# A change to a kernel

A Trainium2 kernel in Tile for eight cores. Each change is traced through the code before it is run; then its result is given, and at the end why.

## The inputs

From the reference program:

~~~python
kernel_name = 'mk_sandwich_d1_jaxref_r4_7a4c79'
_drawn_inputs = setup_float32
def setup_float32(seed: int=0):
    np.random.seed(seed)
    _w = jnp.asarray
    def _L0_attn_setup():
        import jax, jax.numpy as jnp
        import numpy as np
        B, N, D = (8, 256, 256)
        H = 16
        HD = D // H
        key = jax.random.key(0)
        ks = jax.random.split(key, 5)
        s = 0.02
        return {'x': jax.random.normal(ks[0], (B, N, D), dtype=jnp.float32), 'w_attn': jax.random.normal(ks[1], (D, 3 * D), dtype=jnp.float32) * s, 'b_attn': jnp.zeros((3 * D,), dtype=jnp.float32), 'w_proj': jax.random.normal(ks[2], (D, D), dtype=jnp.float32) * s, 'b_proj': jnp.zeros((D,), dtype=jnp.float32)}
    _L0_attn_in = _L0_attn_setup()
    def _L0_ffn_setup():
        import jax, jax.numpy as jnp
        import numpy as np
        D_IN, D_HID = (256, 1024)
        def _ternary(key, shape):
            return jax.random.randint(key, shape, -1, 2).astype(jnp.float32)
        def _tlin(x, w, s):
            return jnp.einsum('bsi,oi->bso', x, w) * s
        key = jax.random.key(0)
        ks = jax.random.split(key, 12)
        inv = lambda fan: 1.0 / np.sqrt(fan).astype(np.float32)
        return {'x': jax.random.normal(ks[0], (4, 512, D_IN), dtype=jnp.float32), 'w1_w': _ternary(ks[1], (D_HID, D_IN)), 'w1_s': jax.random.uniform(ks[2], (D_HID,), dtype=jnp.float32) * inv(D_IN), 'w2_w': _ternary(ks[3], (D_HID, D_IN)), 'w2_s': jax.random.uniform(ks[4], (D_HID,), dtype=jnp.float32) * inv(D_IN), 'h1_w': _ternary(ks[5], (D_HID, D_HID)), 'h1_s': jax.random.uniform(ks[6], (D_HID,), dtype=jnp.float32) * inv(D_HID), 'h2_w': _ternary(ks[7], (D_HID, D_HID)), 'h2_s': jax.random.uniform(ks[8], (D_HID,), dtype=jnp.float32) * inv(D_HID), 'w3_w': _ternary(ks[9], (D_IN, D_HID)), 'w3_s': jax.random.uniform(ks[10], (D_IN,), dtype=jnp.float32) * inv(D_HID)}
    _L0_ffn_in = _L0_ffn_setup()
    _d = {'L0_attn_x': _L0_attn_in['x'], 'L0_attn_w_attn': _L0_attn_in['w_attn'], 'L0_attn_b_attn': _L0_attn_in['b_attn'], 'L0_attn_w_proj': _L0_attn_in['w_proj'], 'L0_attn_b_proj': _L0_attn_in['b_proj'], 'L0_ffn_w1_w': _L0_ffn_in['w1_w'], 'L0_ffn_w1_s': _L0_ffn_in['w1_s'], 'L0_ffn_w2_w': _L0_ffn_in['w2_w'], 'L0_ffn_w2_s': _L0_ffn_in['w2_s'], 'L0_ffn_h1_w': _L0_ffn_in['h1_w'], 'L0_ffn_h1_s': _L0_ffn_in['h1_s'], 'L0_ffn_h2_w': _L0_ffn_in['h2_w'], 'L0_ffn_h2_s': _L0_ffn_in['h2_s'], 'L0_ffn_w3_w': _L0_ffn_in['w3_w'], 'L0_ffn_w3_s': _L0_ffn_in['w3_s']}
    _x0 = _d['L0_attn_x']
    _d['L0_attn_x'] = jax.random.normal(jax.random.fold_in(jax.random.key(0), 1), (1, 4096, 256), dtype=_x0.dtype)
    del _x0
    return _d
def setup_float32(seed=0):
    import zlib
    import numpy as np
    out = dict(_drawn_inputs(seed))
    spreads = {'L0_attn_b_attn': (0.0, 0.1), 'L0_attn_b_proj': (0.0, 0.1)}
    factors = {}
    for name, (base, spread) in spreads.items():
        noise = np.random.default_rng([zlib.crc32(name.encode()), seed]).standard_normal(out[name].shape)
        drawn = base * np.exp(spread * noise) if base else spread * noise
        out[name] = jnp.asarray(drawn.astype(out[name].dtype))
    for name, factor in factors.items():
        out[name] = (out[name] * factor).astype(out[name].dtype)
    return out
def setup_inputs():
    return {k: jnp.asarray(v).astype(jnp.bfloat16) for k, v in setup_float32(0).items()}
~~~

## The kernel

This version passes the check below.

~~~python
import numpy as np
import ml_dtypes
from contextlib import ExitStack
import concourse.bass as bass
from concourse import mybir
BF = mybir.dt.bfloat16
F32 = mybir.dt.float32
ACT = mybir.ActivationFunctionType
ALU = mybir.AluOpType
ENG = mybir.EngineType
CORES = ("core_a", "core_b", "hbm")
GROUPS = [list(range(8))]
D = 256
EPS = 1e-5
CHUNKS = [(0, 256), (256, 384), (384, 512)]
BUDGET = 2048
SAFE_SCORE = 60.0
SAFE_ROW = (SAFE_SCORE * 4.0 / 257.0) ** 2 / 16.0
END = "end"
HOLD = "hold"
LOCK = "lock"
def input_shard_spec():
    return {
        "L0_ffn_w1_w": (CORES, None),
        "L0_ffn_w2_w": (CORES, None),
        "L0_ffn_h1_w": (CORES, None),
        "L0_ffn_h2_w": (CORES, None),
        "L0_ffn_w3_w": (None, CORES),
        "L0_ffn_w1_s": (CORES,),
        "L0_ffn_w2_s": (CORES,),
        "L0_ffn_h1_s": (CORES,),
        "L0_ffn_h2_s": (CORES,),
    }
def _masks():
    k = np.arange(128)[:, None]
    jj = np.arange(16)[None, :]
    return np.stack([(k <= 8 * jj + r) for r in range(8)]).astype(ml_dtypes.bfloat16)
def _slack():
    return (8 * np.arange(128)[:, None] + 7 - np.arange(1032)[None, :]).astype(np.float32)
PACKED = (0,)
def _stream():
    out, cur, fill = [], [], 0
    for ci, (c0, c1) in enumerate(CHUNKS):
        d0, d1 = c0 // 16, c1 // 16
        kbs = [0] + list(range(max(d0, 1), d1)) + list(range(1, d0))
        total = sum(c1 - max(c0, 16 * kb) for kb in kbs)
        cap = 512 if ci in PACKED else -(-total // (-(-total // 512) * 16)) * 16
        for Q in range(4):
            if cur and ci not in PACKED:
                out.append((cur, fill))
                cur, fill = [], 0
            for kb in kbs:
                lo = max(c0, 16 * kb)
                if kb == 0 and cur and fill + c1 - c0 > cap:
                    out.append((cur, fill))
                    cur, fill = [], 0
                while lo < c1:
                    n = min(c1 - lo, cap - fill)
                    cur.append((ci, Q, kb, lo, n, fill, kb == 0 and lo == c0, kb == kbs[-1], kb == kbs[-1] and lo + n == c1))
                    fill += n
                    lo += n
                    if fill == cap:
                        out.append((cur, fill))
                        cur, fill = [], 0
    if cur:
        out.append((cur, fill))
    return out
def kernel(tc, ins, outs):
    nc = tc.nc
    x = ins["L0_attn_x"]
    out = outs[0]
    pid = nc.sync.partition_id()
    iddram = nc.inline_tensor(np.eye(128).astype(ml_dtypes.bfloat16), name="kident")
    mdram = nc.inline_tensor(_masks(), name="kmasks")
    bdram = nc.inline_tensor(np.kron(np.eye(8), np.ones((16, 16))).astype(ml_dtypes.bfloat16), name="kblk")
    fdram = nc.inline_tensor(_slack(), name="kslack")
    with ExitStack() as es:
        P1 = es.enter_context(tc.tile_pool(name="persist", bufs=1))
        PW = es.enter_context(tc.tile_pool(name="work", bufs=3))
        PP = es.enter_context(tc.tile_pool(name="probs", bufs=6))
        OP = es.enter_context(tc.tile_pool(name="psO", bufs=1, space=bass.MemoryType.PSUM))
        MP = es.enter_context(tc.tile_pool(name="psM", bufs=1, space=bass.MemoryType.PSUM))
        eS = ExitStack()
        SP = eS.enter_context(tc.tile_pool(name="psS", bufs=3, space=bass.MemoryType.PSUM))
        e0 = ExitStack()
        P0 = e0.enter_context(tc.tile_pool(name="early", bufs=1))
        def st(nm="s"):
            return SP.tile([128, 2, 512], F32, tag="s", name=nm)
        def mt(nm):
            return MP.tile([128, 512], F32, tag="m", name=nm)[:]
        def ot():
            return OP.tile([128, 512], F32, tag="po", name="po")
        xkv = P0.tile([128, 4, D], BF, name="xkv")
        nc.sync.dma_start(out=xkv[:], in_=x[0].rearrange("(c t p) d -> c p t d", c=8, p=128)[bass.ds(pid, 1)].rearrange("o p t d -> (o p) t d"))
        xq = P1.tile([128, 4, D], BF, name="xq")
        nc.sync.dma_start(out=xq[:], in_=x[0].rearrange("(t p r) d -> r p t d", r=8, p=128)[bass.ds(pid, 1)].rearrange("o p t d -> (o p) t d"))
        dmask = P1.tile([128, 16], BF, name="dmask")
        nc.sync.dma_start(out=dmask[:], in_=mdram[bass.ds(pid, 1)].rearrange("o p f -> (o p) f"))
        wa = P0.tile([128, 2, 768], BF, name="wa")
        nc.scalar.dma_start(out=wa[:], in_=ins["L0_attn_w_attn"][:, :].rearrange("(c p) f -> p c f", p=128))
        ba = P0.tile([1, 768], BF, name="ba")
        nc.scalar.dma_start(out=ba[:], in_=ins["L0_attn_b_attn"][:].unsqueeze(0))
        ident = P1.tile([128, 128], BF, name="ident")
        nc.scalar.dma_start(out=ident[:], in_=iddram[:, :])
        blk = P0.tile([128, 128], BF, name="blk")
        nc.scalar.dma_start(out=blk[:], in_=bdram[:, :])
        wraw = P0.tile([128, 2816], BF, name="wraw")
        nc.sync.dma_start(out=wraw[:, 0:256], in_=ins["L0_ffn_w1_w"][:, :])
        nc.sync.dma_start(out=wraw[:, 256:512], in_=ins["L0_ffn_w2_w"][:, :])
        nc.sync.dma_start(out=wraw[:, 512:1536], in_=ins["L0_ffn_h1_w"][:, :])
        nc.sync.dma_start(out=wraw[:, 1536:2560], in_=ins["L0_ffn_h2_w"][:, :])
        nc.sync.dma_start(out=wraw[:, 2560:2816].rearrange("p (a i) -> p a i", a=2), in_=ins["L0_ffn_w3_w"][:, :].rearrange("(a p) i -> p a i", p=128))
        wp = P1.tile([128, 4, D], BF, name="wp")
        scol = P0.tile([128, 6], BF, name="scol")
        scf = P0.tile([128, 6], F32, name="scf")
        diag = P0.tile([128, 6, 128], BF, name="diag")
        vaug = [P1.tile([128, 32, 8, 32], BF, name=f"vaug{o}") for o in range(2)]
        qT = P1.tile([128, 4, 512], BF, name="qT")
        kown = P0.tile([128, 4, 512], BF, name="kown")
        vown = P0.tile([128, 2, 4, 128], BF, name="vown")
        wown = P0.tile([128, 2816], BF, name="wown")
        kall = P1.tile([128, 4, 8, 512], BF, name="kall")
        vall = [P0.tile([128, 8, 512], BF, name=f"vall{o}") for o in range(2)]
        wall = P1.tile([128, 8, 2816], BF, name="wall")
        two_ones = float(np.array([0x3F803F80], np.uint32).view(np.float32)[0])
        ALL = slice(0, 128)
        def ln_stats(src_list, parts=None):
            n = len(src_list)
            parts = parts or [ALL] * n
            r = parts[0] if n == 1 else ALL
            st6 = PW.tile([128, n, 6], F32, tag="st6", name="st6")
            mv = PW.tile([128, n, 2], F32, tag="mv", name="mv")
            if any(p != r for p in parts):
                nc.vector.memset(mv[:], 1.0)
            for i, s in enumerate(src_list):
                nc.vector.bn_stats(st6[parts[i], i, :], s)
            for i, s in enumerate(src_list):
                nc.vector.bn_aggr(mv[parts[i], i, :], st6[parts[i], i, :])
            ve = PW.tile([128, n], F32, tag="ve", name="ve")
            nc.vector.tensor_scalar(ve[r], mv[r, :, 1], EPS, None, ALU.add)
            rs = PW.tile([128, n], F32, tag="rs", name="rs")
            nc.gpsimd.tensor_tensor(rs[r], ve[r], mhalf[r, 0:n], op=ALU.pow)
            return mv, rs
        def normalize(dst, src, mv, rs, t, eng=None, r=ALL):
            (eng or nc.vector).tensor_scalar(dst, src, mv[r, t, 0:1], rs[r, t:t + 1], ALU.subtract, ALU.mult)
        mhalf = P1.tile([128, 8], F32, name="mhalf")
        mxq = P1.tile([128, 2], F32, name="mxq")
        ones = P1.tile([1, 128], BF, name="ones")
        warm = P1.tile([128, 128], BF, name="warm")
        wqk = P0.tile([128, 2, 2, 16, 32], BF, name="wqk")
        brow = P0.tile([1, 2, 16, 32], BF, name="brow")
        bcol = P0.tile([128, 2, 4], F32, name="bcol")
        onec = P0.tile([128, 1], BF, name="onec")
        bq4 = P0.tile([128, 4], F32, name="bq4")
        flag = P0.tile([1, 1], mybir.dt.int32, name="flag")
        xT = {}
        def spin(n, late=False):
            if n == 0:
                return
            pw = ot()[:] if late else mt("spin")
            for _ in range(n):
                nc.tensor.matmul(pw[:, 0:128], lhsT=warm[:], rhs=warm[:], start=True, stop=True)
        xnt = {}
        def norm(nm, src, mv, rs):
            xnt[nm] = []
            for t in range(4):
                xn = PW.tile([128, D], BF, tag="xn", name="xn", bufs=4)
                normalize(xn[:], src[:, t, :], mv, rs, t)
                xnt[nm].append(xn)
        def trans(nm, h, eng):
            if h == 0:
                xT[nm] = P0.tile([128, 2, 512], BF, name="xT_" + nm)
            ps = st()
            pt = ps[:].rearrange("p a b -> p (a b)").bitcast(BF)
            for i in range(2):
                for c in range(2):
                    nc.tensor.transpose(pt[:, 256 * i + 128 * c:256 * i + 128 * c + 128], xnt[nm][2 * h + i][:, 128 * c:128 * c + 128], ident[:])
            o_ = xT[nm][:, :, 256 * h:256 * h + 256].rearrange("p c (i f) -> p i c f", i=2)
            i_ = pt[:, 0:512].rearrange("p (i c f) -> p i c f", i=2, c=2)
            if eng == "s":
                nc.scalar.copy(o_, i_)
            else:
                nc.vector.tensor_copy(o_, i_)
        def qk(which, nm, Q, dst, eng):
            ps = st()
            for h in range(2):
                for c in range(2):
                    nc.tensor.matmul(ps[:, 0, 256 * h:256 * h + 256], lhsT=wqk[:, which, c, 4 * Q:4 * Q + 4, :].rearrange("p h d -> p (h d)"), rhs=xT[nm][:, c, 256 * h:256 * h + 256], start=(c == 0), stop=(c == 1))
            b = bcol[:, which, Q:Q + 1]
            if which == 0 and eng == "v":
                nc.vector.tensor_scalar(dst, ps[:, 0, :], b, 0.25, ALU.add, ALU.mult)
            elif which == 0:
                nc.scalar.activation(dst, ps[:, 0, :], ACT.Identity, bias=bq4[:, Q:Q + 1], scale=0.25)
            elif eng == "v":
                nc.vector.tensor_scalar(dst, ps[:, 0, :], b, None, ALU.add)
            else:
                nc.scalar.activation(dst, ps[:, 0, :], ACT.Identity, bias=b)
        def vproj(tt):
            ps = st()
            for i in range(2):
                t = 2 * tt + i
                for c in range(2):
                    nc.tensor.matmul(ps[:, i, 0:256], lhsT=xT["kv"][:, c, 128 * t:128 * t + 128], rhs=wa[:, c, 512:768], start=(c == 0), stop=(c == 1))
            (nc.vector.tensor_copy if tt else nc.scalar.copy)(vown[:, :, 2 * tt:2 * tt + 2, :].rearrange("p o t f -> p t o f"), ps[:, :, 0:256].rearrange("p t (o f) -> p t o f", o=2))
        with tc.manual_schedule(engines={ENG.PE, ENG.Activation, ENG.DVE, ENG.Pool}):
            nc.vector.memset(warm[:], 0.0)
            nc.vector.memset(ones[:], 1.0)
            nc.vector.memset(mhalf[:], -0.5)
            nc.vector.memset(onec[:], 1.0)
            nc.vector.memset(brow[:], 0.0)
            nc.vector.memset(brow[:, 1, :, 16:17], 1.0)
            nc.gpsimd.memset(wqk[:], 0.0)
            for o in range(2):
                nc.gpsimd.memset(vaug[o][:].rearrange("p k h d -> p (k h) d")[:, :, 16:32].bitcast(F32), two_ones)
            spin(38)
            nc.scalar.copy(brow[:, :, :, 0:16], ba[:, 0:512].rearrange("p (t h d) -> p t h d", t=2, d=16))
            for c in range(2):
                nc.scalar.copy(wqk[:, :, c, :, 0:16], wa[:, c, 0:512].rearrange("p (t h d) -> p t h d", t=2, d=16))
            pg = ot()[:].rearrange("p (a b) -> p a b", a=2)
            for which in range(2):
                for o in range(2):
                    f0 = 256 * which + 128 * o
                    dst = pg[:, which, 128 * o:128 * o + 128]
                    for c in range(2):
                        nc.tensor.matmul(dst, lhsT=wa[:, c, f0:f0 + 128], rhs=wa[:, c, f0:f0 + 128], start=(c == 0), stop=False)
                    nc.tensor.matmul(dst, lhsT=ba[:, f0:f0 + 128], rhs=ba[:, f0:f0 + 128], start=False, stop=True)
            pb = st()
            for which in range(2):
                for Q in range(4):
                    nc.tensor.matmul(pb[:, 0, 4 * which + Q:4 * which + Q + 1], lhsT=brow[:, which, 4 * Q:4 * Q + 4, :].rearrange("p h d -> p (h d)"), rhs=ones[:, 0:1], start=True, stop=True)
            nc.scalar.copy(bcol[:].rearrange("p w q -> p (w q)"), pb[:, 0, 0:8])
            nc.scalar.mul(bq4[:], pb[:, 0, 0:4], 0.25)
            spin(18)
            mvk, rsk = ln_stats([xkv[:, t, :] for t in range(4)])
            mvq, rsq = ln_stats([xq[:, t, :] for t in range(4)])
            norm("kv", xkv, mvk, rsk)
            trans("kv", 0, "s")
            spin(6)
            trans("kv", 1, "s")
            spin(9)
            norm("q", xq, mvq, rsq)
            qk(1, "kv", 0, kown[:, 0, :], "s")
            gq = P0.tile([128, 256], F32, name="gq")
            nc.vector.tensor_tensor(gq[:].rearrange("p (o f) -> p o f", o=2), pg[:, 0, 0:256].rearrange("p (o f) -> p o f", o=2), blk[:].unsqueeze(1).broadcast_to([128, 2, 128]), op=ALU.mult)
            gg = P0.tile([128, 256], F32, name="gg")
            nc.vector.tensor_tensor(gg[:], gq[:], pg[:, 1, 0:256], op=ALU.mult)
            gr = P0.tile([128, 2], F32, name="gr")
            nc.vector.tensor_reduce(gr[:], gg[:].rearrange("p (o f) -> p o f", o=2), axis=mybir.AxisListType.X, op=ALU.add)
            okf = P0.tile([128, 2], BF, name="okf")
            nc.vector.tensor_scalar(okf[:], gr[:], SAFE_ROW, None, ALU.is_le)
            trans("q", 0, "s")
            vproj(0)
            trans("q", 1, "v")
            vproj(1)
            pf = st()
            for o in range(2):
                nc.tensor.matmul(pf[0:1, 0, 0:1], lhsT=okf[:, o:o + 1], rhs=onec[:], start=(o == 0), stop=(o == 1))
            nc.vector.tensor_copy(flag[:], pf[0:1, 0, 0:1])
            qk(0, "q", 0, qT[:, 0, :], "v")
            qk(1, "kv", 1, kown[:, 1, :], "v")
            qk(0, "q", 1, qT[:, 1, :], "s")
            qk(1, "kv", 2, kown[:, 2, :], "v")
            qk(0, "q", 2, qT[:, 2, :], "s")
            last_t = CHUNKS[-1][0] // 128
            nc.vector.tensor_copy(mxq[:, 0:1], mvq[:, last_t, 0:1])
            nc.vector.tensor_scalar(mxq[:, 1:2], mvq[:, last_t, 1:2], EPS, None, ALU.add)
            nsafe = nc.values_load(flag[0:1, 0:1], min_val=0, max_val=256)
            qk(1, "kv", 3, kown[:, 3, :], "v")
            qk(0, "q", 3, qT[:, 3, :], "s")
        order = [("k", 0), ("v", 0), ("k", 1), ("k", 2), ("v", 1), ("k", 3)]
        with tc.collective(replica_groups=GROUPS, shared_outs=[kall[:]] + [t[:] for t in vall], sems=6) as cc:
            for i, (nm, a) in enumerate(order):
                dst = kall[:, a] if nm == "k" else vall[a][:]
                src = kown[:, a, :] if nm == "k" else vown[:, a, :, :].rearrange("p a f -> p (a f)")
                cc.remote_dma_broadcast_einops(dst, src, remote_sem=cc.sems[i], repeat="R p f -> S p R f")
            for i, (nm, a) in enumerate(order):
                cc.wait_inc(cc.sems[i], 16, acquire=[kall[:, a] if nm == "k" else vall[a][:]])
        with tc.If(nsafe < 256, preferred_fallthrough_block=False):
            slack = wqk[:].rearrange("p a c h d -> p (a c h d)").bitcast(F32)
            pen = wown[:, 0:2048].bitcast(F32)
            sm = xT["kv"][:].rearrange("p c f -> p (c f)").bitcast(F32)
            mneg = xT["q"][:, 0, 0:128]
            mx = PW.tile([128, 8], F32, tag="mx", name="mx", bufs=1)
            mm1 = PW.tile([128, 1], F32, tag="mm1", name="mm1", bufs=1)
            rowm = PW.tile([128, 4], F32, tag="rowm", name="rowm", bufs=1)
            nc.vector.memset(rowm[:], 0.0)
            for p in range(4):
                nc.vector.memset(rowm[32 * p:32 * p + 32, p:p + 1], 1.0)
            qz = [xT["q"][:, 1, 128 * p:128 * p + 128] for p in range(4)]
            tcol = PW.tile([128, 4], F32, tag="tcol", name="tcol", bufs=1)
            nc.sync.dma_start(out=slack, in_=fdram[:, bass.ds(7 - pid, 1024)])
            for t in range(4):
                nc.vector.memset(tcol[:, t:t + 1], 1024.0 * t)
            nc.vector.memset(mneg, 0.0)
            qv = qT[:].rearrange("p q (t f) -> p (q t) f", t=4)
            with tc.For_i(0, 4, 1) as Q:
                with tc.For_i(0, 4, 1) as t:
                    qd = qv[:, bass.ds(4 * Q + t, 1), :].rearrange("p o f -> p (o f)")
                    for p in range(4):
                        nc.vector.tensor_scalar(qz[p], qd, rowm[:, p:p + 1], None, ALU.mult)
                    for g in range(4):
                        nc.vector.tensor_scalar(pen, slack, tcol[:, bass.ds(t, 1)], -1024.0 * g, ALU.add, ALU.add)
                        nc.vector.tensor_scalar(pen, pen, 0.0, 1e30, ALU.min, ALU.mult)
                        for p in range(4):
                            ps = st()
                            for i in range(2):
                                nc.tensor.matmul(ps[:, i, :], lhsT=qz[p], rhs=kall[:, bass.ds(Q, 1), 2 * g + i, :].rearrange("p o f -> p (o f)"), start=True, stop=True)
                            for i in range(2):
                                nc.vector.tensor_tensor(sm, ps[:, i, :], pen[:, 512 * i:512 * i + 512], op=ALU.add)
                                nc.vector.tensor_reduce(mx[:, 4 + i:5 + i], sm, axis=mybir.AxisListType.X, op=ALU.max)
                            if g == 0:
                                nc.vector.tensor_tensor(mx[:, p:p + 1], mx[:, 4:5], mx[:, 5:6], op=ALU.max)
                            else:
                                nc.vector.tensor_tensor(mx[:, 6:7], mx[:, 4:5], mx[:, 5:6], op=ALU.max)
                                nc.vector.tensor_tensor(mx[:, p:p + 1], mx[:, p:p + 1], mx[:, 6:7], op=ALU.max)
                    for p in range(4):
                        nc.vector.tensor_scalar(mneg[:, 32 * p + 16:32 * p + 17], mx[:, p:p + 1], -1.0, None, ALU.mult)
                    ps = st()
                    pt = ps[:].rearrange("p a b -> p (a b)").bitcast(BF)
                    nc.tensor.transpose(pt[:, 0:128], mneg, ident[:])
                    nc.vector.tensor_tensor(qd, qd, pt[:, 0:128], op=ALU.add)
        nc.gpsimd.memset(wp[:], 0.0)
        for p in range(4):
            nc.sync.dma_start(out=wp[32 * p:32 * p + 16, :, :], in_=ins["L0_attn_w_proj"][:, :].rearrange("(q p d) f -> p d q f", p=4, d=16)[p])
        nc.sync.dma_start(out=wp[16:17, 0, :], in_=ins["L0_attn_b_proj"][:].unsqueeze(0))
        bv = P0.tile([128, 4], BF, name="bv")
        nc.gpsimd.memset(bv[:], 0.0)
        for p in range(4):
            nc.sync.dma_start(out=bv[32 * p:32 * p + 16, :], in_=ins["L0_attn_b_attn"][512:768].rearrange("(q p d) -> p d q", p=4, d=16)[p], allow_slow_non_contiguous=True)
        nc.sync.dma_start(out=bv[16:17, 0:1], in_=onec[0:1, 0:1])
        brow2 = brow[:, 0].rearrange("p h d -> p (h d)").rearrange("p (i f) -> p i f", i=2)
        for i, nm in enumerate(["w1_s", "w2_s", "h1_s", "h2_s"]):
            nc.sync.dma_start(out=scol[:, i:i + 1], in_=ins["L0_ffn_" + nm][:].unsqueeze(1), allow_slow_non_contiguous=True)
        nc.sync.dma_start(out=scol[:, 4:6], in_=ins["L0_ffn_w3_s"][:].rearrange("(a p) -> p a", p=128), allow_slow_non_contiguous=True)
        def vcopy(o, r0, r1):
            nc.vector.tensor_copy(vaug[o][:, 4 * r0:4 * r1, :, 0:16], vall[o][:, r0:r1, :].rearrange("p r (t h d) -> p (r t) h d", h=8, d=16))
        def setup():
            nc.vector.tensor_copy(scf[:], scol[:])
            nc.vector.tensor_scalar(scf[:, 1:2], scf[:, 1:2], 0.5, None, ALU.mult)
            for i in range(6):
                nc.vector.tensor_scalar(diag[:, i, :], ident[:], scf[:, i:i + 1], None, ALU.mult)
            kind = [0] * 2 + [1] * 2 + [2] * 8 + [3] * 8 + [4, 5]
            for g in range(0, 22, 4):
                n = min(4, 22 - g)
                pt = mt("wt")
                for i in range(g, g + n):
                    nc.tensor.matmul(pt[:, 128 * (i - g):128 * (i - g) + 128], lhsT=wraw[:, 128 * i:128 * i + 128], rhs=diag[:, kind[i], :], start=True, stop=True)
                nc.vector.tensor_copy(wown[:, 128 * g:128 * g + 128 * n], pt[:, 0:128 * n])
                yield END
            for r in range(0, 4, 2):
                vcopy(1, r, r + 2)
                yield END
            for o in range(2):
                for r in (4, 6):
                    vcopy(o, r, r + 2)
                    yield END
            for c in range(2):
                h = slice(128 * c, 128 * c + 128)
                ps = mt("bp")
                for Q in range(4):
                    nc.tensor.matmul(ps[0:1, 0:128], lhsT=bv[:, Q:Q + 1], rhs=wp[:, Q, h], start=(Q == 0), stop=(Q == 3))
                nc.vector.tensor_copy(brow2[:, 0, h], ps[0:1, 0:128])
                nc.vector.tensor_tensor(brow2[:, 1, h], ps[0:1, 0:128], brow2[:, 0, h], op=ALU.subtract)
                if c == 0:
                    yield END
            for i in range(2):
                nc.sync.dma_start(out=wp[16 + i:17 + i, 0, :], in_=brow2[:, i, :])
        shuf = [16 + (i % 16) for i in range(32)]
        rows = [[(t, slice(max(c0, 128 * t) - 128 * t, min(c1, 128 * t + 128) - 128 * t)) for t in range(c0 // 128, -(-c1 // 128))] for c0, c1 in CHUNKS]
        x1s = [P1.tile([128, len(a), D], F32, name=f"x1_{i}") for i, a in enumerate(rows)]
        aT = [P1.tile([128, 4, c1 - c0], BF, name=f"aT{i}") for i, (c0, c1) in enumerate(CHUNKS)]
        ofins = [P1.tile([128, len(a), D], BF, name=f"ofin{i}") for i, a in enumerate(rows)]
        class Tl:
            pass
        def make_tiles():
            ts = []
            for pieces, w in _stream():
                for pp in range(2):
                    t = Tl()
                    t.pieces, t.w, t.pp = pieces, w, pp
                    ts.append(t)
            return ts
        po_of = {}
        later = []
        def emit_S(t):
            t.s = st()
            for (_, Q, kb, lo, n, off, *_) in t.pieces:
                for i in range(2):
                    p = 2 * t.pp + i
                    nc.tensor.matmul(
                        t.s[:, i, off:off + n],
                        lhsT=kall[32 * p:32 * p + 32, Q, kb // 4, 128 * (kb % 4):128 * (kb % 4) + 128],
                        rhs=qT[32 * p:32 * p + 32, Q, lo:lo + n],
                        start=True, stop=True, tile_position=(32 * p, 0))
        def emit_E(t):
            t.pr = PP.tile([128, 2, 512], BF, tag="pr", name="pr")
            nc.scalar.activation(t.pr[:, :, 0:t.w], t.s[:, :, 0:t.w], ACT.Exp)
            for (_, _, kb, lo, n, off, *_) in t.pieces:
                a, b = max(lo, 16 * kb), min(lo + n, 16 * kb + 16)
                if a < b:
                    v = t.pr[:, :, off + a - lo:off + b - lo]
                    nc.vector.tensor_tensor(v, v, dmask[:, a - 16 * kb:b - 16 * kb].unsqueeze(1).broadcast_to([128, 2, b - a]), op=ALU.mult)
        def finish_heads(ci, Q):
            w = CHUNKS[ci][1] - CHUNKS[ci][0]
            end = ci == len(CHUNKS) - 1 and Q == 3
            po = po_of[ci, Q]
            oc = po
            if not end:
                oc = PW.tile([128, 256], F32, tag="oc", name="oc", bufs=2)
                nc.vector.tensor_copy(oc[:, 0:w], po[:, 0:w])
            rb = PW.tile([128, 256], F32, tag="rb", name="rb", bufs=2)
            nc.vector.stream_shuffle(rb[:, 0:w], oc[:, 0:w], shuf)
            def scale(a, b):
                nc.vector.reciprocal(rb[:, a:b], rb[:, a:b])
                nc.vector.tensor_tensor(aT[ci][:, Q, a:b], oc[:, a:b], rb[:, a:b], op=ALU.mult)
            if end:
                scale(0, w)
            else:
                later.extend(lambda a=a: scale(a, min(a + 128, w)) for a in range(0, w, 128))
        def emit_PV(ta, t, pieces):
            for k, (ci, Q, kb, lo, n, off, first, kend, done_) in enumerate(pieces):
                c0 = CHUNKS[ci][0]
                if first:
                    po_of[ci, Q] = ot()
                for p in range(4):
                    nc.tensor.matmul(
                        po_of[ci, Q][32 * p:32 * p + 32, lo - c0:lo - c0 + n],
                        lhsT=vaug[Q // 2][:, kb, 4 * (Q % 2) + p, :],
                        rhs=(ta, t)[p // 2].pr[:, p % 2, off:off + n],
                        start=first, stop=done_, tile_position=(0, 32 * p))
                if done_:
                    finish_heads(ci, Q)
                    if Q == 3 and ci < len(CHUNKS) - 1:
                        queue.append([ci, ffn(ci, False), 0])
                    return pieces[k + 1:]
            return []
        def ffn(ci, last):
            c0, c1 = CHUNKS[ci]
            w = c1 - c0
            nt = len(rows[ci])
            x1, ofin = x1s[ci], ofins[ci]
            pr = [r for _, r in rows[ci]]
            xqr = [xq[r, t, :] for t, r in rows[ci]]
            cl = [slice(128 * t + r.start - c0, 128 * t + r.stop - c0) for t, r in rows[ci]]
            def bank(nm):
                return tb(nm, last) if last or tail else mt(nm)
            def mm(dst, lhsT, rhs, k, n, pos=None):
                nc.tensor.matmul(dst, lhsT=lhsT, rhs=rhs, start=(k == 0), stop=(k == n - 1), **({"tile_position": (0, pos)} if pos is not None else {}))
            def rowmm(dst, t, lhsT, rhs, k, n):
                mm(dst[pr[t], 256 * t:256 * t + 256], lhsT, rhs, k, n, None if pr[t] == ALL else pr[t].start)
            def copy_rows(dst, src, eng):
                full = [t for t in range(nt) if pr[t] == ALL]
                if full:
                    eng(dst[:, 0:len(full), :], src[:, 0:256 * len(full)].rearrange("p (t f) -> p t f", t=len(full)))
                for t in range(nt):
                    if pr[t] != ALL:
                        eng(dst[pr[t], t, :], src[pr[t], 256 * t:256 * t + 256])
            ysb = None if last else PL.tile([128, nt, D], F32, tag=f"z{ci}", name="ysb", bufs=1)
            if not last:
                for _ in range(nt + 1):
                    yield -2
            if not last:
                yield LOCK
            py = bank("py")
            for t in range(nt):
                for Q in range(4):
                    if last and Q == 3:
                        yield -4
                    yield 256
                    rowmm(py, t, aT[ci][:, Q, cl[t]], wp[:, Q, :], Q, 4)
            if last:
                ysb = py[:, 0:256 * nt].rearrange("p (t f) -> p t f", t=nt)
            else:
                copy_rows(ysb, py, nc.vector.tensor_copy)
                yield END
            mv, rs = ln_stats([ysb[pr[t], t, :] for t in range(nt)], pr)
            yield -6 if last else -2
            eng = nc.vector if last else nc.gpsimd
            for t in range(nt):
                yn = PW.tile([128, D], F32, tag="ynl" if last else "yn", name="yn", bufs=1 if last else 2)
                r = pr[t]
                if last:
                    sm = PW.tile([128, 4], F32, tag="smal", name="sm", bufs=1)
                    nc.vector.scalar_tensor_tensor(yn[r], ysb[r, t, :], mv[r, t, 0:1], xqr[t], ALU.subtract, ALU.mult, accum_out=sm[r, 0:1])
                    nc.vector.tensor_scalar(sm[r, 1:2], sm[r, 0:1], 2.0 / D, None, ALU.mult)
                    nc.vector.tensor_scalar(yn[r], ysb[r, t, :], mv[r, t, 0:1], None, ALU.subtract)
                    nc.vector.scalar_tensor_tensor(sm[r, 2:3], mv[r, t, 1:2], rs[r, t:t + 1], sm[r, 1:2], ALU.mult, ALU.add)
                    nc.vector.scalar_tensor_tensor(sm[r, 3:4], sm[r, 2:3], rs[r, t:t + 1], mxq[r, 1:2], ALU.mult, ALU.add)
                    nc.vector.tensor_scalar(sm[r, 3:4], sm[r, 3:4], EPS, None, ALU.max)
                    rs2 = PW.tile([128, 1], F32, tag="rs2", name="rs2", bufs=1)
                    nc.gpsimd.tensor_tensor(rs2[r], sm[r, 3:4], mhalf[r, 0:1], op=ALU.pow)
                    nc.vector.scalar_tensor_tensor(x1[r, t, :], yn[r], rs[r, t:t + 1], xqr[t], ALU.mult, ALU.add)
                else:
                    normalize(yn[r], ysb[r, t, :], mv, rs, t, eng, r)
                    eng.tensor_tensor(x1[r, t, :], yn[r], xqr[t], op=ALU.add)
            for _ in range(0 if last else nt):
                yield -2
            if last:
                mv, rs = mxq[:].unsqueeze(1), rs2
            else:
                mv, rs = ln_stats([x1[pr[t], t, :] for t in range(nt)], pr)
            yield -7 if last else -2
            x2T = PL.tile([128, 2, w], BF, name=f"x2T{ci}")
            xns = []
            for t in range(nt):
                xn = PW.tile([128, D], BF, tag="xn", name="xn", bufs=4)
                normalize(xn[pr[t]], x1[pr[t], t, :], mv, rs, t, eng, pr[t])
                xns.append(xn)
            if last:
                calm.append(True)
            if not last:
                yield -2
                yield -3
            if not last:
                yield LOCK
            pt = bank("pt").bitcast(BF)
            for t in range(nt):
                for c in range(2):
                    yield 128
                    nc.tensor.transpose(pt[:, w * c + cl[t].start:w * c + cl[t].stop], xns[t][pr[t], 128 * c:128 * c + 128], ident[pr[t], pr[t]])
            nc.vector.tensor_copy(x2T[:], pt[:, 0:2 * w].rearrange("p (c f) -> p c f", c=2))
            yield -1 if last else END
            if last:
                hts = [PP.tile([128, 8, w], BF, tag="pr", name=f"hl{i}") for i in range(3)]
            else:
                hts = [PL.tile([128, 8, w], BF, tag=f"h{ci}", bufs=3, name=f"h{ci}_{i}") for i in range(2)]
            h0 = hts[1]
            G = 256 // w
            if last:
                for R0 in range(0, 8, G):
                    pu = [bank("pu"), bank("pv")]
                    for i in range(2):
                        for r in range(G):
                            for c in range(2):
                                yield w
                                mm(pu[i][:, r * w:r * w + w], wall[:, R0 + r, 256 * i + 128 * c:256 * i + 128 * c + 128], x2T[:, c, :], c, 2)
                    u, u2 = [a[:, 0:G * w].rearrange("p (r f) -> p r f", r=G) for a in pu]
                    g = PW.tile([128, G, w], F32, tag="gg", name="g", bufs=2)
                    nc.scalar.activation(g[:], u, ACT.Tanh, scale=0.5)
                    v = PW.tile([128, G, w], BF, tag="vv", name="v", bufs=3)
                    nc.scalar.copy(v[:], u2)
                    gb = PW.tile([128, G, w], BF, tag="gb", name="gb", bufs=3)
                    nc.vector.scalar_tensor_tensor(gb[:], g[:], 1.0, u, ALU.add, ALU.mult)
                    if R0:
                        nc.vector.tensor_tensor(h0[:, R0 - G:R0, :], prev[0][:], prev[1][:], op=ALU.mult)
                    prev = (gb, v)
                nc.vector.tensor_tensor(h0[:, 8 - G:8, :], prev[0][:], prev[1][:], op=ALU.mult)
                yield -4
            else:
                g = hts[0]
                rpb = min(4, 512 // w)
                nr = rpb // 2
                pre = PL.tile([128, 8, 2, w], BF, name=f"pre{ci}")
                def tanh(R):
                    nc.scalar.activation(g[:, R:R + 2 * nr, :], pre[:, R:R + 2 * nr, 0, :], ACT.Tanh, scale=0.5)
                def gate(R):
                    v = slice(R, R + 2 * nr)
                    nc.vector.scalar_tensor_tensor(pre[:, v, 0, :], g[:, v, :], 1.0, pre[:, v, 0, :], ALU.add, ALU.mult)
                    nc.vector.tensor_tensor(h0[:, v, :], pre[:, v, 0, :], pre[:, v, 1, :], op=ALU.mult)
                for R0 in range(0, 8, nr):
                    if R0 >= 3 * nr and R0 // nr % 2:
                        tanh(R0 - 3 * nr)
                    if R0 >= 4 * nr and R0 // nr % 2 == 0:
                        gate(R0 - 4 * nr)
                    yield LOCK
                    pu = bank("pu")
                    for r in range(nr):
                        for i in range(2):
                            o = (2 * r + i) * w
                            for c in range(2):
                                yield w
                                mm(pu[:, o:o + w], wall[:, R0 + r, 256 * i + 128 * c:256 * i + 128 * c + 128], x2T[:, c, :], c, 2)
                    nc.vector.tensor_copy(pre[:, R0:R0 + nr, :, :].rearrange("p r i f -> p (r i f)"), pu[:, 0:2 * nr * w])
                    yield END
                gate(8 - 4 * nr)
                yield -2
                tanh(8 - 2 * nr)
                yield -2
                gate(8 - 2 * nr)
                yield -2
            src = h0
            for li in range(2):
                if last:
                    dst = hts[2 - 2 * li]
                    for R0 in range(0, 8, G):
                        ph = bank("ph")
                        for R in range(R0, R0 + G):
                            for k in range(8):
                                b = 512 + 1024 * li + 128 * k
                                yield w
                                mm(ph[:, w * (R - R0):w * (R - R0) + w], wall[:, R, b:b + 128], src[:, k, :], k, 8)
                        nc.scalar.activation(dst[:, R0:R0 + G, :], ph[:, 0:G * w].rearrange("p (r f) -> p r f", r=G), ACT.Gelu)
                        yield END
                else:
                    dst = PL.tile([128, 8, w], BF, tag=f"h{ci}", bufs=3, name=f"h{li + 1}_{ci}")
                    prh = pre[:].rearrange("p r i f -> p (r i f)").rearrange("p (l r f) -> p l r f", l=2, r=8)[:, li]
                    kept = 0
                    for R0 in range(0, 8, rpb):
                        yield LOCK
                        ph = bank("ph")
                        for r in range(rpb):
                            R = R0 + r
                            for k in range(8):
                                b = 512 + 1024 * li + 128 * k
                                yield w
                                mm(ph[:, r * w:r * w + w], wall[:, R, b:b + 128], src[:, k, :], k, 8)
                        if tail:
                            if kept:
                                nc.scalar.activation(dst[:, 0:kept], prh[:, 0:kept], ACT.Gelu)
                                kept = 0
                            nc.scalar.activation(dst[:, R0:R0 + rpb, :], ph[:, 0:rpb * w].rearrange("p (r f) -> p r f", r=rpb), ACT.Gelu)
                        else:
                            nc.vector.tensor_copy(prh[:, R0:R0 + rpb, :], ph[:, 0:rpb * w].rearrange("p (r f) -> p r f", r=rpb))
                            kept = R0 + rpb
                        yield END
                    if (ci, li) == (0, 1) and kept:
                        held.append((dst, prh))
                        while held:
                            yield HOLD
                    else:
                        both = len(held)
                        for d, p in held:
                            nc.scalar.activation(d[:], p, ACT.Gelu)
                        held.clear()
                        if kept:
                            nc.scalar.activation(dst[:], prh, ACT.Gelu)
                        yield -20 if both else -12 if kept else -7
                src = dst
            z = None if last else PL.tile([128, nt, D], F32, tag=f"z{ci}", name="z", bufs=1)
            if not last:
                yield LOCK
            pz = bank("pz") if last else mt("pz")
            for t in range(nt):
                for k in range(8):
                    yield 256
                    rowmm(pz, t, src[:, k, cl[t]], wall[:, k, 2560:2816], k, 8)
            if last:
                z = pz[:, 0:256 * nt].rearrange("p (t f) -> p t f", t=nt)
            else:
                copy_rows(z, pz, nc.scalar.copy if tail else nc.vector.tensor_copy)
                yield END
            mv, rs = ln_stats([z[pr[t], t, :] for t in range(nt)], pr)
            for t in range(nt):
                if not last:
                    yield -1
                while near and not calm and not last:
                    yield HOLD
                zn = PW.tile([128, D], F32, tag="ynl" if last else "yn", name="zn", bufs=1 if last else 2)
                r = pr[t]
                if last:
                    nc.vector.tensor_scalar(zn[r], z[r, t, :], mv[r, t, 0:1], None, ALU.subtract)
                    nc.vector.scalar_tensor_tensor(ofin[r, t, :], zn[r], rs[r, t:t + 1], x1[r, t, :], ALU.mult, ALU.add)
                else:
                    normalize(zn[r], z[r, t, :], mv, rs, t, eng, r)
                    eng.tensor_tensor(ofin[r, t, :], zn[r], x1[r, t, :], op=ALU.add)
            yield END
        def gather(ci):
            oall = PL.tile([128, 8, len(rows[ci]), D], BF, name=f"oall{ci}")
            if ci == len(CHUNKS) - 1:
                ((t, r),) = rows[ci]
                parts = [(a, a + 32, 0, 1) for a in range(r.start, r.stop, 32)]
            elif any(r != ALL for _, r in rows[ci]):
                parts = [(r.start, r.stop, i, i + 1) for i, (t, r) in enumerate(rows[ci])]
            else:
                parts = [(0, 128, 0, len(rows[ci]))]
            with tc.collective(replica_groups=GROUPS, shared_outs=[oall[min(p[0] for p in parts):max(p[1] for p in parts)]], sems=len(parts)) as cc:
                for i, (a, b, u, v) in enumerate(parts):
                    cc.remote_dma_broadcast_einops(oall[a:b, :, u:v, :].rearrange("p r t d -> p r (t d)"), ofins[ci][a:b, u:v, :].rearrange("p t d -> p (t d)"), remote_sem=cc.sems[i], repeat="R p f -> S p R f")
                for i, (a, b, u, v) in enumerate(parts):
                    cc.wait_inc(cc.sems[i], 16, acquire=[oall[a:b, :, u:v, :]])
            for i, (a, b, u, v) in enumerate(parts):
                for t in range(u, v):
                    (nc.scalar if i % 2 else nc.sync).dma_start(out=out[0].rearrange("(t p r) d -> t p r d", p=128, r=8)[rows[ci][t][0], a:b], in_=oall[a:b, :, t, :])
        tail = []
        turn = [0, 0]
        def tb(nm, last):
            turn[last] += 1
            return TP.tile([128, 512], F32, tag=f"t{(1 + turn[1]) % 6 if last else turn[0] % 2}", name=nm)[:]
        held = []
        calm = []
        near = []
        owner = [None]
        tiles = make_tiles()
        n = len(tiles)
        queue = [[None, setup(), 0]]
        done = []
        def advance(e, budget, pe):
            while True:
                if e[2] is LOCK:
                    if not pe:
                        return "blocked", budget
                    if owner[0] is not None:
                        return HOLD, budget
                    owner[0] = e
                    e[2] = 0
                elif e[2]:
                    if not pe:
                        return "blocked", budget
                    if budget < e[2]:
                        return "spent", budget
                    budget -= e[2]
                    e[2] = 0
                try:
                    r = next(e[1])
                except StopIteration:
                    done.append(e[0])
                    queue.remove(e)
                    return "done", budget
                if r is LOCK:
                    e[2] = LOCK
                    continue
                if r is END or r is HOLD:
                    if r is END and owner[0] is e:
                        owner[0] = None
                    return r, budget
                if r <= 0:
                    return -r, budget
                e[2] = r
        def keep_clock(n):
            if n:
                sp = mt("hold")
                for _ in range(n):
                    nc.tensor.matmul(sp, lhsT=warm[:], rhs=wall[:, 0, 0:512], start=True, stop=True)
        def run_bg(budget):
            pe, idle = True, 0
            for e in sorted(queue, key=lambda e: e is not owner[0]):
                r, budget = advance(e, budget, pe)
                if r in ("end", "spent"):
                    pe = False
                elif r == HOLD:
                    idle = max(idle, 2)
                elif r not in ("done", "blocked"):
                    idle = max(idle, r)
            if owner[0] is None and (pe or idle >= 7):
                keep_clock(min(idle, int(budget) // 512 if idle < 7 else idle + 3))
        def step(j):
            if j >= n - 6:
                near.append(True)
            emit_E(tiles[j])
            emit_E(tiles[j + 1])
            if j == 0:
                vcopy(0, 0, 2)
                vcopy(0, 2, 4)
            for f in later[:1]:
                f()
            del later[:1]
            if j + 2 < n:
                emit_S(tiles[j + 2])
                emit_S(tiles[j + 3])
            rest = []
            if j >= 2:
                rest = emit_PV(tiles[j - 2], tiles[j - 1], tiles[j - 1].pieces)
            if 4 <= j < n - 2:
                run_bg(BUDGET if j < n - 4 else BUDGET // 2)
            if rest:
                emit_PV(tiles[j - 2], tiles[j - 1], rest)
        MANUAL = {ENG.PE, ENG.Activation, ENG.DVE}
        j = 0
        with tc.manual_schedule(engines=MANUAL):
            emit_S(tiles[0])
            emit_S(tiles[1])
            while queue:
                step(j)
                j += 2
        with tc.collective(replica_groups=GROUPS, shared_outs=[wall[:]], sems=1) as cc:
            cc.remote_dma_broadcast_einops(wall[:], wown[:], remote_sem=cc.sems[0], repeat="R p f -> S p R f")
            cc.wait_inc(cc.sems[0], 16, acquire=[wall[:]])
        e0.close()
        PL = es.enter_context(tc.tile_pool(name="late", bufs=1, reuse_waits="tile"))
        with tc.manual_schedule(engines=MANUAL | {ENG.Pool}):
            while j < n:
                step(j)
                j += 2
            emit_PV(tiles[n - 2], tiles[n - 1], tiles[n - 1].pieces)
            eS.close()
            TP = es.enter_context(tc.tile_pool(name="psT", bufs=1, space=bass.MemoryType.PSUM, reuse_waits="tile"))
            tail.append(True)
            fill = list(queue)
            e = [len(CHUNKS) - 1, ffn(len(CHUNKS) - 1, True), 0]
            queue.append(e)
            while e in queue:
                r, _ = advance(e, 1e9, True)
                if r == "done":
                    break
                n512 = 0 if r == "end" else r
                left = 512 * n512
                pe = n512 > 0
                for f in fill:
                    while f in queue:
                        k, left = advance(f, left, pe)
                        if k != "end" or left < 512:
                            break
                spin(int(left) // 128, True)
            while queue:
                run_bg(1e9)
        for ci in range(len(CHUNKS)):
            gather(ci)
~~~

## The check

Each version is built for the chip and then run in the instruction-level simulator with its race detector on. The run must end, and the outputs must be finite and agree with the reference within bounds. A version can fail by a data race, a semaphore race, a deadlock, NaN or inf, wrong values, a read of memory that it has not written, or a refusal by the build. The simulator fills memory that was never written with NaN and refuses most reads of bytes that still belong to an earlier tile. Tile gives a tile its slot at its first write; tiles of one tag take their slots in the order in which the code first writes them, while other ready work may be reordered; a deadlock over slots is found when the kernel is built. The race detector takes semaphore waits and drains, with what follows from them, as order. Queue order serves between TensorE's matmuls and transposes, except in the row-tile case below; on another engine it does not order a compute instruction's write after an earlier compute instruction's read, whatever the distance. It also counts as data races, when nothing orders them, two engines on one PSUM bank and 32-partition quadrant, reads included; two matmuls from different row tiles of one tiling mode into one bank and quadrant; and two Pool instructions in which different Q7 cores both read or both write the same 16 partitions, the cores being counted from each operand's start partition. A wait on an engine's compute instruction covers its earlier compute instructions. Most reads of SBUF or PSUM bytes last written under another tensor's name are refused, padding included.

## Change 1, to the kernel above

~~~diff
--- before.py
+++ after.py
@@ -37,7 +37,7 @@
     return np.stack([(k <= 8 * jj + r) for r in range(8)]).astype(ml_dtypes.bfloat16)
 def _slack():
     return (8 * np.arange(128)[:, None] + 7 - np.arange(1032)[None, :]).astype(np.float32)
-PACKED = (0,)
+PACKED = (0,1)
 def _stream():
     out, cur, fill = [], [], 0
     for ci, (c0, c1) in enumerate(CHUNKS):
~~~

### Trace

1. The diff has one hunk: `PACKED = (0,)` becomes `(0,1)`. In `_stream()` it alters chunk 1's `cap` and stops the flush before each chunk 1 head group. Piece lists, `n`, the background step count, and through them the tags used by `tb` change. No shape, semaphore or pool changes.

2. Stream before. Chunk 0 has 2176 columns per Q. Q0 to Q2 give 13 entries, the last 384 wide because 384+256 > 512. Q3 gives 4 full entries and 128 over. Chunk 1 has 128+576+1920 = 2624 per Q, cap 448, 6 entries per Q. Chunk 2 has 3648, cap 464, 8 entries per Q. Total: 13+4+1+24+32 = 74, `n` = 148.

3. Stream after. Entry 17 keeps its 128 columns and takes chunk 1 Q0. Chunk 1 heads start at fills 128, 192, 256 and 320; each plus 128 fits, so kb 0 is never split. 128+4*2624 = 10624 = 20*512+384, entries 17 to 37. Chunk 2 flushes the 384. Total 70, `n` = 140.

4. Does the mixed entry break PV? `emit_PV` returns `pieces[k + 1:]` at `done_`, and `step` emits `rest` after `finish_heads` copied `po` to `oc`. kb 0 comes whole with `start=first`, covering all 128 columns before later blocks add. The diagonal mask uses a and b per piece. This closes, and width stays at most 512.

5. Is `aT` written in time? ffn(0) waits `nt + 1` = 3 steps and two `later` scales run in the next two; ffn(1) waits two steps for one scale. This closes.

6. Background timeline, in pair steps (j/2). `setup` ends at 15. ffn(0) enters at 18, as before: py 21, pt 28, gates 29 to 36, waits 37 to 39, h1 40 to 47 (four 4096-column groups, two steps each), `yield -12` at 48, h2 49 to 56, `held` at 57. ffn(1) enters at 38 (formerly 42) and stops at LOCK in either case; it gets py at 48, pt at 57, gates 58 to 61, waits 62 to 64, h1 from 65.

7. Where does the main loop stop? `4 <= j < n - 2` ends background work at step 68 now, with `BUDGET // 2` there (formerly 72). ffn(1) h1 needs 8192 columns; steps 65 to 68 give 3*2048+1024 = 7168. The tail therefore begins with ffn(1) owning a half-filled h1 group in `mt`, 1024 columns short, and ffn(0) in `while held`.

8. Could `held` hang for ever? With `tail` set, ffn(1) finishes h1, then `for d, p in held` and `held.clear()` run. ffn(0) is released. This closes.

9. Tail trips:
 - Trip 1: last returns 4, left 2048. ffn(0) HOLD; ffn(1) spends 1024, END, then clears `held` and yields -20.
 - Trip 2: last returns 6, left 3072. ffn(0) locks `mt("pz")` and spends 3072 of 4096; ffn(1) finds the lock taken.
 - Trip 3: last returns 7, left 3584. ffn(0) spends 1024 and ENDs; ffn(1) locks and starts h2 in `bank("ph")`. `turn[0]` = 1, tag t1. It spends 2560 of 4096, 20 of 32 matmuls.
 - Trip 4: last returns 1, left 512. ffn(1) issues 4 more, 24 of 32.

10. Which tags does the last ffn take? `(1 + turn[1]) % 6`: py t2, pt t3, then pu/pv t4, t5 at R0=0 and t0, t1 at R0=2. Its R0 loop yields only positive widths, paid from 1e9, so trip 5 runs all four R0 rounds before any fill.

11. Is t1 free at R0=2? Pool psT has `bufs=1`. The ffn(1) tile on t1 still has 8 matmuls and its Gelu read to come, all traced after trip 5's R0 rounds. PE is in `manual_schedule`, so its order is code order. The last ffn's first pv matmul waits for the release of the ffn(1) tile; that release needs matmuls behind it on the same PE queue. This is a cycle.

12. Does the old stream meet it? There, step 69 cleared `held`, 70 and 71 did ffn(0)'s pz, and step 72 put 1024 columns of h2's first group in `mt`. Trip 1 adds 2048; trip 2 finishes it and puts 2048 into t1; trip 3 finishes t1 and reads it. t1 is released before trip 5. The difference is the four lost steps.

13. Finding: the packing arithmetic and PV accumulation hold, so no wrong value is expected from them. The slot cycle on psT tag t1 is fixed by code order, and the slot check meets it at build before any simulation. Forecast: a deadlock.

Verdict before the run: it deadlocks (chance of passing: 4 in 100).

### Result

The version deadlocked.

~~~text
concourse.bass_interp.DeadlockException: Deadlock detected!
Tile pv_4783 (needed by I-4788, InstMatmult from kernel.py::448) is waiting for a slot of tag 't1' of pool 'psT' (bufs=1); all of that tag's slots are held by ph_4728.
If the tiles on a line above must be live at the same time, raise bufs= for their tag or give some of them another tag.
Core 0, ins I-4789, InstMatmult from kernel.py::448 deadlocked waiting for instruction I-4788, InstMatmult from kernel.py::448 to start in instruction I-4789
Core 0, ins I-4790, InstMatmult from kernel.py::448 deadlocked waiting for instruction I-4789, InstMatmult from kernel.py::448 to start in instruction I-4790
Core 0, ins I-4795, InstTensorCopy from kernel.py::541 deadlocked waiting for instruction I-4789, InstMatmult from kernel.py::448 to complete in instruction I-4795
Core 0, ins I-4795, InstTensorCopy from kernel.py::541 deadlocked waiting for instruction I-4791, InstMatmult from kernel.py::448 to complete in instruction I-4795
Core 0, ins I-4804, InstMatmult from kernel.py::448 deadlocked waiting for instruction I-4803, InstMatmult from /opt
~~~

## Trying a fix

Step 11 of the trace found this fault, with the tags of step 10: `pv_4783` waits for tag `t1` of pool `psT`, held by `ph_4728`, whose last matmuls stand later on the PE queue. A repair can part the tags of `ffn(2, True)` from those that a suspended fill may hold.

~~~diff
--- before.py
+++ after.py
@@ -676,5 +676,5 @@
         def tb(nm, last):
             turn[last] += 1
-            return TP.tile([128, 512], F32, tag=f"t{(1 + turn[1]) % 6 if last else turn[0] % 2}", name=nm)[:]
+            return TP.tile([128, 512], F32, tag=f"t{2 + (3 + turn[1]) % 4 if last else turn[0] % 2}", name=nm)[:]
         held = []
         calm = []
~~~

The last chunk now cycles through t2 to t5 and the fills through t0 and t1, so an unfinished `ph` cannot block it. The last chunk needs two live banks at most, and every tile four turns older has all its reads traced. The pool still has six banks. What remains is the new tail order: `mv` and `rs` have three slots for at most three generators, `pz` shares `mt` under the lock. No second fault is visible. Chance of passing: 90 in 100.

The patched version passed the check.

The run confirms that the build now finds a slot order and that the simulation ends with values in bounds and no race; the patched version was not run on a chip. The patch cures the cycle, since the two groups of tags no longer meet, and keeps `PACKED = (0,1)`. It gives up reuse distance: the last ffn takes a bank again after four `tb` calls, formerly six, so some of its matmuls wait for more recent reads.

## Why change 1 failed

A tile's slot is freed only by its last use, and in `manual_schedule` PE keeps code order. The message names the tag and the tile that holds its only slot; the fixed order comes from the code. In the original kernel the first h2 group went into `mt`; the second took t1 and was drained in the third tail trip, before `pv` needed that tag.

The build stops during ordering, so no program reaches a chip.

The trace in hindsight. The forecast was right, and by the real cause. Steps 9 to 11 decided it, and the message confirms tag, pool, `bufs=1` and both tile names.

Recounted: 2176, 2624 and 3648 columns per Q; 74 against 70 entries; 7168 of 8192 h1 columns by step 68; tail fills of 2048, 3072, 3584 and 512. All agree with the code, as does step 12's account of the old stream.

The result settles that the slot cycle is met before any simulation. The PV packing cleared in steps 3 to 5 stands in the patched version, which changes only the tags and passes.

To carry over. When a change alters the number of steps that pace interleaved background work, replay where each generator stands at the hand-over. Then check that no tile needs a slot of a tag while every slot of that tag is held by a tile with writes or reads that must come after the new tile's first write, as they do when they stand later in a fixed engine order. With `bufs=1` one unfinished tile of another generator is enough.
